# Attention-weighted 3x3 convolution and spectral pole mixing over 32 images

A Trainium2 kernel in raw Bass, and a series of changes to it. Each change is traced through the code, then its result is given.

The kernel runs in phases that share SBUF by scope: `statistics_phase` computes group statistics, attention weights and pole tables, `wave_phase` convolves each sample from split fp16 rows and sends its spectrum to `coef` in DRAM, `mixing_phase` updates `coef` in place over 32 groups of 8 rows, and `inverse_phase` transforms back and writes `out`. Each phase is one `nc.Block` in which the engines follow their own instruction streams and are ordered only by named semaphores. `Chain.link` attaches an increment to an instruction and makes the same engine wait for it, so linked steps run strictly one after another. In `wave_phase` the rows of `x` arrive in six chunks in the two halves of `raw_x`, paced by `normed`. In `mixing_phase` the buffers `S[0]` and `S[1]` first hold setup tables and are then cleared to serve as the two alternating targets of `empty`.

## The inputs

The reference program's inputs, by name, type and shape:

~~~text
x: float32 [32, 16, 256, 256]
L0_conv_weight: float32 [4, 16, 16, 3, 3]
L0_conv_attn_w1: float32 [4, 16]
L0_conv_attn_b1: float32 [4]
L0_conv_attn_w2: float32 [4, 4]
L0_conv_attn_b2: float32 [4]
L1_conv_ty: float32 [1, 256]
L1_conv_tx: float32 [1, 256]
L1_conv_weights_pole1: complex64 [16, 16, 4]
L1_conv_weights_pole2: complex64 [16, 16, 4]
L1_conv_weights_residue: complex64 [16, 16, 4, 4]
~~~

## The kernel

This version passes the check below. Parts that the changes do not touch are left out, as marked.

~~~python
from contextlib import ExitStack
import numpy as np
import concourse.bass as bass
from concourse import mybir
B, C, H, W = 32, 16, 256, 256
KE = 4
HID = C // 4
NG = 8
M = 4
P = 128
PIX = H * W
EPS = 1e-5
NPAR = KE + 7
PI2 = 6.283185307179586
RI, RO = 8, 6
NJ = -(-H // RO)
NO = RO * C
XP = W + 2
JB = 5
CHUNK = 8
CHUNKS = [(a, min(a + CHUNK, NJ)) for a in range(0, NJ, CHUNK)]
F32 = mybir.dt.float32
F16 = mybir.dt.float16
PIX_SCALE = 64.0
W_TOP = 1024.0
TABLE_TOP = 16384.0
ALU = mybir.AluOpType
ACT = mybir.ActivationFunctionType
AX = mybir.AxisListType
CONST = {}
# ... lines 31 to 39 left out
NCONST = _at
ORDERED = np.r_[np.arange(0, 128, 2), np.arange(1, 128, 2)]
# ... lines 42 to 100 left out
class Chain:
    def __init__(self, eng, sem, per=None):
        self.eng, self.sem, self.base, self.n, self.per = eng, sem, 0, 0, per
    def sample(self, n):
# ... lines 105 to 107 left out
    def link(self, ins):
        self.n += 1
        ins.then_inc(self.sem, 1)
        self.eng.wait_ge(self.sem, self.base + self.n)
    def close(self):
        assert self.n == self.per, (self.n, self.per)
RING = 3
SPAN = 2
assert 5 * SPAN == B // RING
class PoleScratch:
    def __init__(self, nc, ctx):
        new = lambda name, shape: ctx.enter_context(nc.sbuf_tensor(name, shape, F32))
# ... lines 120 to 156 left out
def statistics_phase(nc, io, keep, const):
    with ExitStack() as ctx:
        ring = [ctx.enter_context(nc.sbuf_tensor(f"x_in{r}", [P, PIX * C // P], F32)) for r in range(RING)]
        stats = ctx.enter_context(nc.sbuf_tensor("stats0", [P, 16, 6], F32))
        pause = ctx.enter_context(nc.sbuf_tensor("pause", [P, 1], F32))
        mv_one = ctx.enter_context(nc.sbuf_tensor("mv_one", [P, 2], F32))
        mv = ctx.enter_context(nc.sbuf_tensor("mv", [P, 2, B], F32))
        msq = ctx.enter_context(nc.sbuf_tensor("msq", [P, B], F32))
        spread = ctx.enter_context(nc.sbuf_tensor("spread", [P, B, NG], F32))
        gstat = ctx.enter_context(nc.sbuf_tensor("gstat", [P, 3, B], F32))
        grstd = ctx.enter_context(nc.sbuf_tensor("grstd", [P, B], F32))
        pooled = ctx.enter_context(nc.sbuf_tensor("pooled", [P, B], F32))
        w1T = ctx.enter_context(nc.sbuf_tensor("w1T", [C, HID], F32))
        b1 = ctx.enter_context(nc.sbuf_tensor("b1", [HID, 1], F32))
        w2b = ctx.enter_context(nc.sbuf_tensor("w2b", [HID + 1, KE], F32))
        hid = ctx.enter_context(nc.sbuf_tensor("hid", [HID + 1, B], F32))
        att = ctx.enter_context(nc.sbuf_tensor("att", [B, KE], F32))
        att_e = ctx.enter_context(nc.sbuf_tensor("att_e", [B, KE], F32))
        att_1 = ctx.enter_context(nc.sbuf_tensor("att_1", [B, 4], F32))
        att_d = ctx.enter_context(nc.sbuf_tensor("att_d", [B, B, KE], F32))
        psG = ctx.enter_context(nc.psum_tensor("psG", [P, 512], F32))
        psH = ctx.enter_context(nc.psum_tensor("psH", [P, 512], F32))
        psL = ctx.enter_context(nc.psum_tensor("psL", [P, 512], F32))
        psA = ctx.enter_context(nc.psum_tensor("psA", [P, 512], F32))
        sem = lambda name: ctx.enter_context(nc.semaphore(name))
        const_in, small_in, x_in, x_used = sem("const_in"), sem("small_in"), [sem(f"x_in_{r}") for r in range(RING)], sem("x_used")
        top = ctx.enter_context(nc.sbuf_tensor("top", [P, 6], F32))
# ... lines 184 to 189 left out
        w0, om = (ctx.enter_context(nc.sbuf_tensor(a, b, F32)) for a, b in (("w0", [P, 2]), ("om", [P, 2, 4])))
# ... lines 191 to 193 left out
        def _(sp):
# ... lines 195 to 200 left out
            xs = io["x"].rearrange("b c (q h) w -> b (c q) (h w)", q=8)
            def load(b, r):
                sp.dma_start(ring[r][:], xs[bass.ds(b, 1)].rearrange("o p n -> (o p) n")).then_inc(x_in[r], 16)
            for r in range(RING):
# ... lines 205 to 328 left out
        def _(pe):
            pe.wait_ge(const_in, 16)
            pe.wait_ge(grouped, 1)
            pe.matmul(psG[:, 0:2 * B], cst(const, "group_mean"), mv[:].rearrange("p a b -> p (a b)"), start=True, stop=True)
            pe.matmul(psG[:, 2 * B:3 * B], cst(const, "chan_mean"), mv[:, 0], start=True, stop=True)
            pe.matmul(psA[:, 0:B * NG], cst(const, "ones"), spread[:].rearrange("p b g -> p (b g)"), start=True, stop=True).then_inc(pooled_ok, 1)
            pe.wait_ge(grouped, 2)
            pe.wait_ge(small_in, 16 * (4 + RI))
            pe.matmul(psH[0:HID, 0:B], w1T[:], pooled[0:C, :], start=True, stop=True).then_inc(hid_raw, 1)
            pe.wait_ge(hid_ok, 2)
            pe.matmul(psL[0:B, 0:KE], hid[:], w2b[:], start=True, stop=True).then_inc(logits, 1)
            pe.wait_ge(att_ok, 1)
            pe.wait_ge(params, 1)
            pe.matmul(psA[:, 256:256 + B * KE], cst(const, "ones")[0:B, :], att_d[:].rearrange("p b k -> p (b k)"), start=True, stop=True).then_inc(att_all, 1)
        @block.gpsimd
        def _(pool):
            pl = Chain(pool, pool_chain).link
            pool.wait_ge(const_in, 16)
            pool.wait_ge(om_ok, 2)
            pool.wait_ge(lam_in, 32)
            for k in range(4):
                axis, t = divmod(k, 2)
                if t == 0:
                    pole_parts(pool, pl, tables[axis], pole)
                for sign in range(2):
                    num, rec = pole.nums[k % 2][:, sign], pole.recs[k % 2][:, sign]
                    pl(pool.tensor_scalar(num, pole.li[:], om[:, axis, 2 * t + sign:2 * t + sign + 1], None, ALU.subtract))
                    pl(pool.tensor_tensor(rec, num, num, ALU.mult))
                    pl(pool.tensor_tensor(rec, rec, pole.sq[:], ALU.add))
                pool.sem_inc(below, 1)
                if t == 1:
                    for h in range(2):
                        pool.wait_ge(above, 2 * axis + h + 1)
                        pole_basis(pool, pl, const, ("freq_y", "freq_x")[axis], h, pole, tables[axis])
            pool.wait_ge(top_own, 1)
            nc.gpsimd.partition_all_reduce(top[:, 4:5], top[:, 3:4], P, bass.bass_isa.ReduceOp.max).then_inc(top_all, 1)
        @block.scalar
        def _(act):
            act.wait_ge(shifted, 1)
            act.activation(gstat[:, 2], gstat[:, 1], ACT.Sqrt).then_inc(rooted, 1)
            act.wait_ge(shifted, 2)
            act.activation(att_e[:], att[:], ACT.Exp).then_inc(expd, 1)
GROUPS = [(JB * g, min(JB * g + JB, NJ)) for g in range(-(-NJ // JB))]
NGR = len(GROUPS)
LAG_Y, LAG_E, LAG_M = 4, 6, 7
SUM_AT = 2
def spectral_order():
    order = []
    for k in range(NG + LAG_M):
# ... lines 378 to 385 left out
        if 0 <= k - LAG_M < NG:
            order.append(("pole_x", k - LAG_M, 0))
    return order
ORDER = spectral_order()
FILL = {}
for _step in ORDER:
    if _step[0] in ("wave_y", "pole_y"):
        FILL[_step] = len(FILL)
FILLS = len(FILL)
PAIRS = NGR + NG
assert PAIRS % 2 == 1 and FILLS % 2 == 0
def chunk_of(j):
    return [c for c, (a, b) in enumerate(CHUNKS) if a <= j < b][0]
def sample_of(ap, n):
    return ap[bass.ds(n, 1)]
def for_samples(eng, body):
    with eng.Fori(0, B - 3, 2) as it:
        for s in range(2):
            body(it + s, s, False)
    for s in range(2):
        body(B - 2 + s, s, s == 1)
def wave_phase(nc, io, keep, const):
    with ExitStack() as ctx:
        sb = lambda name, shape: ctx.enter_context(nc.sbuf_tensor(name, shape, F32))
        Xs = [ctx.enter_context(nc.sbuf_tensor(f"X{r}", [P, NJ, XP], F16)) for r in range(2)]
        raw_x = sb("raw_x", [P, 2, CHUNK, W])
        U = [sb(f"U{r}", [P, 8192]) for r in range(2)]
        tab_y, tab_x = keep["tab_y"], keep["tab_x"]
        Wm = sb("Wm", [P, 2, C, 64])
        wraw = sb("wraw", [P, C * M, 2])
        cur = sb("cur", [P, NPAR])
        wb = sb("wb", [P, 3, NO])
        ws = [ctx.enter_context(nc.sbuf_tensor(f"ws{r}", [P, 3, NO], F16)) for r in range(2)]
# ... lines 419 to 421 left out
        F = sb("F", [P, 2 * P])
# ... lines 423 to 428 left out
        r2 = sb("r2", [P, NG])
        psV = ctx.enter_context(nc.psum_tensor("psV", [P, 2, 2, 512], F32))
        psC = ctx.enter_context(nc.psum_tensor("psC", [P, 2, 512], F32))
        psM = ctx.enter_context(nc.psum_tensor("psM", [P, 512], F32))
        psS = ctx.enter_context(nc.psum_tensor("psS", [P, 512], F32))
        sem = lambda name: ctx.enter_context(nc.semaphore(name))
        table_in, rows_in = sem("table_in"), sem("rows_in")
        cleared = sem("x_cleared")
        x_in = [sem(f"xc_in{c}") for c in range(len(CHUNKS))]
        high_ok, wm_ok = sem("high_ok"), sem("wm_ok")
        values, z_sum, half_ok = sem("values"), sem("z_sum"), sem("half_ok")
        normed, weights = sem("normed"), sem("weights")
        v_filled, v_emptied, c_filled, c_emptied = sem("v_filled"), sem("v_emptied"), sem("c_filled"), sem("c_emptied")
        chain, own, mean_ok = sem("chain1"), sem("own1"), sem("mean_ok")
        part_stats, stat_sum, var_ok, rooted, scale_ok, z_fixed = (sem(s) for s in ("part_stats", "stat_sum", "var_ok", "rooted1", "scale_ok", "z_fixed"))
        m_filled, m_used, g_ok, r_done, rr_ok, rr_stored, c_stored = (sem(s) for s in ("m_filled", "m_used", "g_ok", "r_done", "rr_ok", "rr_stored", "c_stored"))
        block = ctx.enter_context(nc.Block())
        Yv = lambda s: U[s][:].rearrange("p (h o y) -> p h o y", h=2, o=C)
        Zv = lambda s: U[1 - s][:].rearrange("p (h i k) -> p h i k", h=2, i=C)
        Cv = lambda s: U[s][:].rearrange("p (t i k) -> p t i k", t=2, i=C)
        dft_x = cst(const, "dft_x").rearrange("p (h k) -> p h k", h=2)
        dft_y = cst(const, "dft_y").rearrange("p (h k) -> p h k", h=2)
        mean128 = sb("mean128", [P, P])
        halves = sb("halves", [P, 2, 512])
        @block.sync
        def _(sp):
            sp.wait_ge(cleared, 2)
            def load(n, first, end):
                for c, (j0, j1) in list(enumerate(CHUNKS))[first:end]:
                    sp.wait_ge(normed, len(CHUNKS) * n + c + 1)
                    for dy in range(RI):
                        a = max(j0, 1) if dy == 0 else j0
                        b = min(j1, NJ - 1) if RO * (NJ - 1) - 1 + dy >= H else j1
                        row = RO * a - 1 + dy
                        src = sample_of(io["x"], n)[:, :, row:row + RO * (b - a - 1) + 1:RO, :].rearrange("o c j w -> (o c) j w")
                        sp.dma_start(raw_x[dy * C:(dy + 1) * C, c % 2, a - j0:b - j0], src).then_inc(x_in[c], 16)
            load(0, 0, 2)
            wr = wraw[:].rearrange("p (i m) c -> p i m c", i=C)
            for c in range(2):
                for q in range(M):
                    for p in range(M):
                        a = c * 64 + q * 16
                        sp.dma_start(wr[a:a + 16, :, p], io["res"][:, :, p, q].rearrange("i k c -> k i c")).then_inc(table_in, 16)
            load(0, 2, len(CHUNKS))
            for c in range(2):
                for p in range(M):
                    a = c * 64 + p * 16
                    for r, name in enumerate(("p1", "p2")):
                        sp.dma_start(keep["lam"][r][a:a + 16], io[name][:, :, p, :]).then_inc(rows_in, 16)
                    for m in range(M):
                        sp.dma_start(keep["res_rows"][a:a + 16, :, m], io["res"][:, :, m, p]).then_inc(rows_in, 16)
            def body(n, s, last):
                if not last:
                    load(n + 1, 0, 2)
                sp.wait_ge(rr_ok, n + 1)
                sp.dma_start(sample_of(io["rbd"], n).rearrange("o p m -> (o p) m"), rr[:]).then_inc(rr_stored, 16)
                if not last:
                    load(n + 1, 2, len(CHUNKS))
                for t in range(2):
                    sp.wait_ge(c_emptied, FILLS * n + 2 + FILL["wave_y", NG - 1, t] + 1)
                    dst = sample_of(io["coef"], n)[:, t * P:(t + 1) * P].rearrange("o p i k -> (o p) (i k)")
                    sp.dma_start(dst, U[s][:, 4096 * t:4096 * (t + 1)]).then_inc(c_stored, 16)
            for_samples(sp, body)
            sp.wait_ge(rr_ok, B + 1)
            sp.dma_start(io["rbd"][B], rr[:]).then_inc(rr_stored, 16)
            sp.wait_ge(rows_in, 16 * 2 * M * (2 + M))
            sp.wait_ge(rr_stored, 16 + 16 * (B + 1))
            sp.wait_ge(c_stored, 32 + 32 * B)
        @block.vector
        def _(dve):
            dve.memset(raw_x[:, 0, 0:1], 0.0).then_inc(cleared, 1)
            dve.memset(raw_x[:, (len(CHUNKS) - 1) % 2, (NJ - 1) % CHUNK:(NJ - 1) % CHUNK + 1], 0.0).then_inc(cleared, 1)
            for a in (0, W + 1):
                dve.memset(Xs[0][:, :, a:a + 1], 0.0).then_inc(cleared, 1)
                dve.memset(Xs[1][:, :, a:a + 1], 0.0).then_inc(cleared, 1)
            dve.sem_inc(normed, 2)
            dve.sem_inc(rr_stored, 16)
# ... lines 506 to 524 left out
            def body(n, s, last):
# ... lines 526 to 528 left out
                Y, Z = Yv(s), Zv(s)
                def wave_x(g):
# ... lines 531 to 534 left out
                    slot = (s + q) % 2
                    for h, op in enumerate((ALU.add, ALU.subtract)):
                        out = Z[:, h, 2 * g:2 * g + 2].rearrange("p i k -> p (i k)")
                        ins = dve.tensor_tensor(out, psV[:, slot, 0], halves[:, slot], op)
# ... lines 539 to 542 left out
                def take_mean(g):
                    dve.wait_ge(z_sum, NG * n + g + 1)
                    z0 = Z[:, 0, 2 * g:2 * g + 2, 0]
                    dve.tensor_scalar(z0, z0, sm[:, 4, g:g + 1], None, ALU.add).then_inc(z_fixed, 1)
                for q, (j0, j1) in enumerate(GROUPS):
                    rows = min(RO * j1, H) - RO * j0
                    slot = (s + q) % 2
                    dve.wait_ge(half_ok, PAIRS * n + q + 1)
                    if q == 0 and not last:
                        take_values(n + 1)
                    for h, op in enumerate((ALU.add, ALU.subtract)):
                        ins = dve.tensor_tensor(Y[:, h, :, RO * j0:RO * j0 + rows].rearrange("p o y -> p y o"),
                                                psV[:, slot, 0, 0:rows * C].rearrange("p (y o) -> p y o", o=C),
# ... lines 556 to 605 left out
                if not last:
                    prepare(n + 1)
                dve.wait_ge(wm_ok, 2)
                for q in range(4):
                    dve.wait_ge(m_filled, 4 * n + q + 1)
# ... lines 611 to 635 left out
        def _(pool):
            def rest(n, c):
                j0, j1 = CHUNKS[c]
                pool.wait_ge(high_ok, len(CHUNKS) * n + c + 1)
                pool.tensor_tensor(Xs[1][:, j0:j1, 1:W + 1], raw_x[:, c % 2, 0:j1 - j0], Xs[0][:, j0:j1, 1:W + 1], ALU.subtract).then_inc(normed, 1)
            for c in range(len(CHUNKS)):
                rest(0, c)
            pool.wait_ge(table_in, 16 * 2 * M * M)
            for comp in range(2):
                pool.tensor_tensor(Wm[:, comp].rearrange("p i (m k) -> p (i m) k", m=M),
                                   wraw[:, :, comp:comp + 1].broadcast_to([P, C * M, 16]),
                                   cst(const, "same16").rearrange("p (o k) -> p o k", o=1).broadcast_to([P, C * M, 16]), ALU.mult).then_inc(wm_ok, 1)
            def body(n, s, last):
                if not last:
                    for c in range(len(CHUNKS)):
                        rest(n + 1, c)
            for_samples(pool, body)
        @block.tensor
        def _(pe):
            pe.wait_ge(cleared, 6)
            pe.wait_ge(g_ok, 1)
            def pole_result(n):
# ... lines 658 to 660 left out
            def body(n, s, last):
                Y, Z, Cc = Yv(s), Zv(s), Cv(s)
                pe.wait_ge(weights, n + 1)
                for q, (j0, j1) in enumerate(GROUPS):
                    pe.wait_ge(v_emptied, PAIRS * n + q + 1)
                    for h in range(2):
                        out = psV[:, (s + q) % 2, h]
                        for j in range(j0, j1):
                            if h == 0 and any(j == a for a, _b in CHUNKS):
                                pe.wait_ge(normed, 2 + len(CHUNKS) * n + chunk_of(j) + 1)
                            for t, (xr, wr) in enumerate((x, w) for x, w in ((0, 0), (0, 1), (1, 0))):
                                for dx in range(3):
# ... lines 673 to 726 left out
        def _(act):
# ... lines 728 to 730 left out
            def norm(n, c, part):
# ... lines 732 to 746 left out
                if part:
                    ins.then_inc(high_ok, 1)
            for c in range(len(CHUNKS)):
                for part in range(2):
                    norm(0, c, part)
# ... lines 752 to 754 left out
            def body(n, s, last):
                Cc = Cv(s)
                for q, (j0, j1) in enumerate(GROUPS):
                    half(n, s, q, (j1 - j0) * NO)
                    if not last and ("rows", q, 0) in NORM_AFTER:
# ... lines 760 to 782 left out
def chunk_end(c):
    return (CHUNKS[c][1] - 1) // JB + 1
NORM_AFTER = tuple(("rows", q, 0) for q in range(3, 7)) + tuple(("wave_y", g, 1) for g in range(NG))
assert len(NORM_AFTER) == 2 * len(CHUNKS) and all(3 + 2 * c >= chunk_end(c) - 1 for c in range(2))
PRE_LINKS = 6
DVE_LINKS = 29
KG = 8
NGRP = 256 // KG
UB = 32
NU = P // UB
HEADS = 8
PAD = 32
def pole_sums(dve, link, const, axis, w0, rw, lam, s, even, odd, swapped):
    n = C * 129
    t = [x[:, 0:n] for x in s]
    v = lambda x: x.rearrange("p (k b) -> p k b", k=C)
    ramp = cst(const, "ramp").rearrange("p (s b) -> p s b", s=2)
    link(dve.tensor_scalar(rw[:], ramp, w0[:, axis:axis + 1], None, ALU.mult))
    re = lam[:, :, 0:1].broadcast_to([P, C, 129])
    im = lam[:, :, 1:2].broadcast_to([P, C, 129])
    link(dve.tensor_tensor(v(t[4]), re, re, ALU.mult))
    for sign in range(2):
        num, rec = t[2 * sign], t[2 * sign + 1]
        w = rw[:, sign:sign + 1, :].broadcast_to([P, C, 129])
        link(dve.tensor_tensor(v(num), im, w, ALU.subtract))
        link(dve.tensor_tensor(rec, num, num, ALU.mult))
        link(dve.tensor_tensor(rec, rec, t[4], ALU.add))
        link(dve.reciprocal(rec, rec))
        link(dve.tensor_tensor(num, num, rec, ALU.mult))
    m0, m1 = cst(const, "half")[:, 0:1], cst(const, "half")[:, 1:2]
    for out, op in ((even, ALU.add), (odd, ALU.subtract)):
        link(dve.tensor_tensor(t[4], t[1], t[3], op))
        link(dve.tensor_tensor(v(t[4]), v(t[4]), re, ALU.mult))
        link(dve.tensor_tensor(t[5], t[0], t[2], op))
        if swapped and out is odd:
            link(dve.tensor_scalar(t[4], t[4], m1, None, ALU.mult))
            link(dve.scalar_tensor_tensor(out=out, in0=t[5], scalar=m0, in1=t[4], op0=ALU.mult, op1=ALU.subtract))
        elif swapped:
            link(dve.tensor_scalar(t[5], t[5], m1, None, ALU.mult))
            link(dve.tensor_scalar(t[4], t[4], m0, None, ALU.mult))
            link(dve.tensor_tensor(t[5], t[5], t[4], ALU.add))
            link(dve.tensor_scalar(out, t[5], -1.0, None, ALU.mult))
        else:
            link(dve.tensor_scalar(t[4], t[4], m0, None, ALU.mult))
            link(dve.scalar_tensor_tensor(out=out, in0=t[5], scalar=m1, in1=t[4], op0=ALU.mult, op1=ALU.subtract))
def mixing_phase(nc, io, keep):
    with ExitStack() as ctx:
        sb = lambda name, shape: ctx.enter_context(nc.sbuf_tensor(name, shape, F32))
        Dp = [sb(f"D{r}", [P, B * 256 + 192]) for r in range(2)]
        S = [sb(f"S{r}", [P, UB, 2, P]) for r in range(2)]
        R = [sb(f"R{r}", [P, UB, 2, B]) for r in range(2)]
        raw = sb("raw", [P, UB, 2, B])
        sb16 = lambda name, shape: ctx.enter_context(nc.sbuf_tensor(name, shape, F16))
        A16 = [sb16(f"A16_{r}", [P, 2, C, 129]) for r in range(2)]
        T16 = sb16("T16", [P, 2, C * P * 2])
        D = [t[:, 0:B * 256].rearrange("p (n l) -> p n l", n=B) for t in Dp]
        def columns(s, u, b0, n, streams=2):
            if streams == 2:
                return D[s].rearrange("p n (h c b) -> p h b c n", h=2, c=2)[:, u // 2, UB * (u % 2) + b0:UB * (u % 2) + b0 + n]
            start = 128 * (u // 2) + UB * (u % 2) + b0
            v = Dp[s][:, start:start + B * 256].rearrange("p (n l) -> p n l", n=B)[:, :, 0:192]
            return v.rearrange("p n (c o) -> p c n o", c=3)[:, :, :, 0]
        bd = sb16("bd", [P, 2, 2, C, P])
        const = sb("const2", [P, SMALL[1] - SMALL[0]])
        lam = keep["lam"]
        same_neg = sb("same_neg", [P, 16])
        same = sb16("same", [P, 2, 16])
# ... lines 850 to 853 left out
        psG = ctx.enter_context(nc.psum_tensor("psG2", [P, 4, 512], F32))
        psX = ctx.enter_context(nc.psum_tensor("psX", [P, 4, 512], F32))
        sem = lambda name: ctx.enter_context(nc.semaphore(name))
        const_in, chain, rows_ok, t_filled, t_ok, s_clear = (sem(x) for x in ("const_in2", "chain2", "rows_ok", "t_filled", "t_ok", "s_clear"))
        d_in = [ctx.enter_context(nc.semaphore(f"d_in{r}")) for r in range(2)]
        d_stored, bd_ok, s_filled, s_act, s_dve = (sem(x) for x in ("d_stored", "bd_ok", "s_filled", "s_act", "s_dve"))
        turned, raw_ok, mixed, m_emptied, minus_ok, stdp_ok = (sem(x) for x in ("turned", "raw_ok", "mixed", "m_emptied", "minus_ok", "stdp_ok"))
        own_x, all_x, own_y, all_y, back_ok = (sem(x) for x in ("own_x", "all_x", "own_y", "all_y", "back_ok"))
        scaled = sem("scaled")
        block = ctx.enter_context(nc.Block())
        c_ = lambda name: cst_small(const, name)
# ... lines 865 to 867 left out
        Be, Bo = flat(S[0], 0, n129), flat(S[0], n129, n129)
        wq = keep["res_rows"][:].rearrange("p k m c -> p (k m c)")
        xs = [flat(S[0], 2 * n129 + 128 + 64 * r, 64) for r in range(3)]
        lhs = [flat(S[1], 2048 * r, 2048) for r in range(2)]
        T32 = flat(S[1], 4096, C * P * 2)
        T = T32.rearrange("p (k b q) -> p k b q", k=C, q=2)
# ... lines 874 to 878 left out
        def _(sp):
            sp.dma_start(const[:], io["const"][:, SMALL[0]:SMALL[1]]).then_inc(const_in, 16)
            sp.wait_ge(stdp_ok, 1)
            src = io["coef"].rearrange("b (g r) i l -> g (r i) b l", r=KG)
            def load(g, s):
                sp.dma_start(D[s], src[bass.ds(g, 1)].rearrange("o p b l -> (o p) b l")).then_inc(d_in[s], 16)
            load(0, 0)
            load(1, 1)
            def body(g, s, more):
                sp.wait_ge(m_emptied, 4 + 4 * NU * (g + 1))
                sp.dma_start(src[bass.ds(g, 1)].rearrange("o p b l -> (o p) b l"), D[s]).then_inc(d_stored, 16)
                sp.wait_ge(d_stored, 16 * (g + 1))
                if more:
                    load(g + 2, s)
            with sp.Fori(0, NGRP - 3, 2) as it:
                for s in range(2):
                    body(it + s, s, True)
            for s in range(2):
                body(NGRP - 2 + s, s, False)
# ... lines 898 to 906 left out
        def _(dve):
# ... lines 908 to 911 left out
            link(dve.tensor_scalar(w0[:], w0[:], PI2 / 256, None, ALU.mult))
            pole_sums(dve, link, {"small": const}, 1, w0, rw, lam[1], scratch, Be, Bo, False)
            m0, m1 = c_("half")[:, 0:1], c_("half")[:, 1:2]
            wr, wi = (wq.rearrange("p (n c) -> p n c", c=2)[:, :, r] for r in range(2))
            link(dve.tensor_scalar(xs[2], wi, m1, None, ALU.mult))
            link(dve.scalar_tensor_tensor(out=xs[0], in0=wr, scalar=m0, in1=xs[2], op0=ALU.mult, op1=ALU.subtract))
            link(dve.tensor_scalar(xs[2], wr, m1, None, ALU.mult))
            link(dve.scalar_tensor_tensor(out=xs[1], in0=wi, scalar=m0, in1=xs[2], op0=ALU.mult, op1=ALU.add))
            link(dve.tensor_scalar(xs[2], xs[1], -1.0, None, ALU.mult))
            link(dve.tensor_scalar(same_neg[:], c_("same16"), -1.0, None, ALU.mult))
            link(dve.tensor_copy(same[:, 0], c_("same16")))
            link(dve.tensor_copy(same[:, 1], same_neg[:]))
            on_channel = c_("same16").rearrange("p (a o i) -> p a o i", a=1, o=1)
            for r, parts in enumerate(((xs[0], xs[1]), (xs[2], xs[0]))):
                for c, x in enumerate(parts):
                    out = lhs[r].rearrange("p (k c m i) -> p c k m i", k=C, c=2, m=M)[:, c]
                    ins = dve.tensor_tensor(out, x.rearrange("p (k m o) -> p k m o", k=C, o=1).broadcast_to([P, C, M, 16]),
                                            on_channel.broadcast_to([P, C, M, 16]), ALU.mult)
            ins.then_inc(rows_ok, 1)
            pole_sums(dve, link, {"small": const}, 0, w0, rw, lam[0], scratch, A32[0], A32[1], True)
            def largest(parts, out, tmp):
                for r, x in enumerate(parts):
                    for sign, op in enumerate((ALU.max, ALU.min)):
                        link(dve.tensor_reduce(tmp if r + sign else out, x.rearrange("p k b -> p b k"), AX.X, op))
                        if sign:
                            link(dve.tensor_scalar(tmp, tmp, -1.0, None, ALU.mult))
                        if r + sign:
                            link(dve.tensor_tensor(out, out, tmp, ALU.max))
                return dve.tensor_scalar(out, out, 1e-30, None, ALU.max)
            def split(x, scale, high, low):
                link(dve.tensor_tensor(x, x, scale, ALU.mult))
                link(dve.tensor_copy(high, x))
                link(dve.tensor_tensor(low, x, high, ALU.subtract))
            largest([x.rearrange("p (k b) -> p k b", k=C) for x in A32], most_y[:, 0], most_y[:, 1]).then_inc(own_y, 1)
            dve.wait_ge(t_ok, C)
            largest([T[:, :, :, q] for q in range(2)], most_x[:, 0], most_x[:, 1]).then_inc(own_x, 1)
            dve.wait_ge(all_y, 1)
# ... lines 949 to 964 left out
            split(v(T32), most_x[:, 0].rearrange("p (a b o) -> p a b o", a=1, o=1).broadcast_to([P, C, P, 2]), v(T16[:, 0]), v(T16[:, 1]))
            for r in range(2):
                link(dve.memset(Dp[r][:, B * 256:], 0.0))
            kv = raw[:].rearrange("p a b c -> p (a b c)")[:, 0:B * NG].rearrange("p (b g) -> p b g", g=NG)
            link(dve.tensor_tensor(kv, keep["std2"][:], c_("keep8").rearrange("p (o g) -> p o g", o=1).broadcast_to([P, B, NG]), ALU.mult))
            dve.tensor_reduce(stdp[:], kv, AX.X, ALU.add).then_inc(stdp_ok, 1)
            def band(g):
                first = isinstance(g, int) and g == 0
                for part in range(2):
                    v = bd[:, part].rearrange("p s k (a c i) -> p s c k a i", a=4, c=2)
                    for sign, tabs in enumerate(((0, 1), (1, 0))):
                        for cs, r in enumerate(tabs):
                            mk = same[:, 1 if sign == 1 and cs == 0 else 0].rearrange("p (a o i) -> p a o i", a=1, o=1)
                            src = A16[r][:, part]
                            sv = src[:, :, bass.ds(g * 4, 4)].rearrange("p k (a o) -> p k a o", o=1)
                            out = v[:, sign, cs]
                            ins = dve.tensor_tensor(out, sv.broadcast_to([P, C, 4, 16]), mk.broadcast_to([P, C, 4, 16]), ALU.mult)
                            if first and sign == 1 and cs == 1:
                                link(ins)
                                ins = dve.tensor_tensor(out[:, :, 0], src[:, :, 128:129].broadcast_to([P, C, 16]),
                                                        same[:, 0:1].broadcast_to([P, C, 16]), ALU.mult)
                ins.then_inc(bd_ok, 1)
            def empty(U, s):
                empty_straight(dve, dve.tensor_copy, U, s, 2, (2, 3), s_dve)
                empty_straight(dve, dve.tensor_copy, U, s, 3, (0, 1, 2, 3), s_dve)
            band(0)
            dve.sem_inc(s_dve, 2)
            dve.sem_inc(m_emptied, 4)
            dve.wait_ge(s_clear, 1)
            empty(0, 0)
            dve.wait_ge(s_clear, 2)
            def body(g, s, last):
                dve.tensor_copy(back_g[:, s:s + 1], back_y[:, bass.ds(g, 1)]).then_inc(back_ok, 1)
                for u in range(NU):
                    U = g * NU + u
                    if not (last and u == NU - 1):
                        empty(U + 1, (u + 1) % 2)
                    if u == 0:
                        dve.wait_ge(back_ok, g + 1)
                    if u == NU - 2 and not last:
                        band(g + 1)
                    dve.wait_ge(raw_ok, U + 1)
                    for f in range(4):
                        dve.wait_ge(mixed, 8 + 4 * U + f + 1)
                        at = UB * u + HEADS * f
                        pf = psX[:, f].rearrange("p (b n) -> p b n", b=HEADS)
                        dve.scalar_tensor_tensor(out=pf, in0=pf, scalar=back_g[:, s:s + 1], op0=ALU.mult, op1=ALU.mult,
                                                 in1=back_x[:, at:at + HEADS].rearrange("p (b o) -> p b o", o=1).broadcast_to([P, HEADS, 2 * B])).then_inc(scaled, 1)
                    for f in range(4):
                        dve.wait_ge(scaled, 4 * U + f + 1)
                        dve.tensor_tensor(columns(s, u, HEADS * f, HEADS), psX[:, f].rearrange("p (b c n) -> p b c n", b=HEADS, c=2),
                                          raw[:, HEADS * f:HEADS * f + HEADS], ALU.add).then_inc(m_emptied, 1)
            for_samples(dve, body)
        @block.scalar
        def _(act):
            act.wait_ge(const_in, 16)
            act.activation(minus[:], c_("half")[:, 0:1], ACT.Identity, bias=c_("minus_one"), scale=0.0).then_inc(minus_ok, 1)
            for k in range(C):
# ... lines 1023 to 1026 left out
                act.wait_ge(minus_ok, k + 2)
                act.activation(T[:, k, 0:1, 1], b[:, P:P + 1], ACT.Identity, scale=0.25).then_inc(t_ok, 1)
            act.sem_inc(s_act, 3)
            def empty(U, s):
                copy = lambda out, in_: act.activation(out, in_, ACT.Identity)
                empty_straight(act, copy, U, s, 0, (0, 1, 2, 3), s_act)
                empty_straight(act, copy, U, s, 1, (0, 1, 2, 3), s_act)
                empty_straight(act, copy, U, s, 2, (0, 1), s_act)
            act.wait_ge(s_clear, 1)
            empty(0, 0)
            act.wait_ge(s_clear, 2)
            def body(g, s, last):
                for u in range(NU):
                    if not (last and u == NU - 1):
                        empty(g * NU + u + 1, (u + 1) % 2)
            for_samples(act, body)
        @block.gpsimd
        def _(pool):
            pool.sem_inc(mixed, 8)
            pool.wait_ge(own_y, 1)
            nc.gpsimd.partition_all_reduce(most_y[:, 1], most_y[:, 0], P, bass.bass_isa.ReduceOp.max).then_inc(all_y, 1)
            pool.wait_ge(own_x, 1)
            nc.gpsimd.partition_all_reduce(most_x[:, 1], most_x[:, 0], P, bass.bass_isa.ReduceOp.max).then_inc(all_x, 1)
            pool.wait_ge(t_ok, C)
            pool.memset(S[0][:], 0.0).then_inc(s_clear, 1)
            pool.wait_ge(minus_ok, 1)
            pool.wait_ge(stdp_ok, 1)
            pool.memset(S[1][:], 0.0).then_inc(s_clear, 1)
            def turn(g, u, s):
                U = g * NU + u
                v = columns(s, u, 0, UB)
                if u == 0:
                    pool.wait_ge(d_in[s], 8 * (g - s) + 16)
                pool.wait_ge(mixed, 4 * U + 4)
# ... lines 1061 to 1063 left out
            def body(g, s, last):
                for u in range(NU):
                    U = g * NU + u
                    pool.wait_ge(m_emptied, 4 * U + 4)
                    pool.tensor_tensor(raw[:], columns(s, u, 0, UB), stdp[:].rearrange("p (a o n) -> p a o n", a=1, o=1).broadcast_to([P, UB, 2, B]),
                                       ALU.mult).then_inc(raw_ok, 1)
                    if u < NU - 1:
                        turn(g, u + 1, s)
                    elif not last:
                        turn(g + 1, 0, 1 - s)
            for_samples(pool, body)
        @block.tensor
        def _(pe):
            pe.wait_ge(rows_ok, 1)
            for k in range(C):
                if k >= 4:
                    pe.wait_ge(t_ok, k - 3)
                pe.matmul(psG[:, k % 4, 0:129], lhs[0][:, P * k:P * (k + 1)], Be[:, 129 * k:129 * (k + 1)], start=True, stop=True)
                pe.matmul(psG[:, k % 4, 256:256 + P], lhs[1][:, P * k:P * (k + 1)], Bo[:, 129 * k:129 * k + P], start=True, stop=True).then_inc(t_filled, 1)
            pe.wait_ge(t_ok, C)
            def coefficients(g, u):
                U = g * NU + u
                if u == 0:
                    pe.wait_ge(bd_ok, g + 1)
                for f in range(4):
# ... lines 1089 to 1092 left out
                    for k in range(8):
                        kk = 8 * (f % 2) + k
                        at = (kk * P + UB * u) * 2
                        for t, (b, x) in enumerate(((0, 0), (0, 1), (1, 0))):
                            mm = pe.matmul(psG[:, f, 64 * k:64 * k + 64], bd[:, b, f // 2, kk], T16[:, x, at:at + 64], start=(t == 0), stop=(t == 2))
                    mm.then_inc(s_filled, 1)
            coefficients(0, 0)
            def body(g, s, last):
                for u in range(NU):
                    U = g * NU + u
# ... lines 1103 to 1127 left out
def inverse_phase(nc, io, keep):
    with ExitStack() as ctx:
        sb = lambda name, shape: ctx.enter_context(nc.sbuf_tensor(name, shape, F32))
        G = [sb(f"G{r}", [P, 2, C, 256]) for r in range(2)]
# ... lines 1132 to 1134 left out
        O = [sb(f"O{r}", [P, 4, 2, W]) for r in range(4)]
# ... lines 1136 to 1141 left out
        psT = ctx.enter_context(nc.psum_tensor("psT3", [P, 2, 512], F32))
        psA = ctx.enter_context(nc.psum_tensor("psA3", [P, 4, 512], F32))
        psB = ctx.enter_context(nc.psum_tensor("psB3", [P, 2, 512], F32))
        sem = lambda name: ctx.enter_context(nc.semaphore(name))
        tin, chain, own, arg_ok, fun_ok, e_ok = (sem(x) for x in ("tin3", "chain3", "own3", "arg_ok", "fun_ok", "e_ok"))
        g_in = [ctx.enter_context(nc.semaphore(f"g_in{r}")) for r in range(2)]
        stored = [ctx.enter_context(nc.semaphore(f"stored{q}")) for q in range(4)]
        ha_ok, hb_ok, t_filled, t_emptied, a_filled, a_emptied, b_filled, b_emptied = (sem(x) for x in ("ha_ok", "hb_ok", "t3_filled", "t3_emptied", "a_filled", "a_emptied", "b_filled", "b_emptied"))
        block = ctx.enter_context(nc.Block())
        TF = C * W // 512
# ... lines 1152 to 1154 left out
        def _(sp):
# ... lines 1156 to 1161 left out
            sp.wait_ge(e_ok, 2)
            def load(n, s):
                src = sample_of(io["coef"], n).rearrange("o (t p) i k -> (o t) p (i k)", t=2)
                for t in range(2):
                    sp.dma_start(G[s][:, t].rearrange("p i k -> p (i k)"), src[t]).then_inc(g_in[s], 16)
                sp.dma_start(Rt[s][:], sample_of(io["rbd"], n + 1).rearrange("o p m -> (o p) m")).then_inc(g_in[s], 16)
            load(0, 0)
            def body(n, s, last):
                if not last:
                    sp.wait_ge(a_filled, C * n)
                    load(n + 1, 1 - s)
                for q in range(4):
                    sp.wait_ge(b_emptied, 2 + C * n + 4 * q + 4)
                    dst = sample_of(io["out"], n)[:, 4 * q:4 * q + 4].rearrange("o c (h p) x -> p (o c) h x", h=2)
                    sp.dma_start(dst, O[q][:]).then_inc(stored[q], 16)
# ... lines 1177 to 1190 left out
        def _(dve):
# ... lines 1192 to 1197 left out
            for ax in range(2):
# ... lines 1199 to 1206 left out
                link(dve.tensor_scalar(arg, arg, 0.4999999, -0.4999999, ALU.min, ALU.max))
                dve.tensor_tensor(v(mag), lam[ax][:, :, 0:1].broadcast_to([P, C, 256]), time, ALU.mult).then_inc(arg_ok, 1)
            for ax in range(2):
                dve.wait_ge(fun_ok, ax + 1)
# ... lines 1211 to 1217 left out
            def body(n, s, last):
                dve.wait_ge(b_emptied, C * n + 2)
                ins = dve.tensor_copy(bt[:].rearrange("p (o g) -> p o g", o=1), keep["bias"][:, bass.ds(n, 1), :])
                ins.then_inc(own, 1)
                dve.wait_ge(own, n + 1)
                for k in range(C + LAG_B):
                    if k < C:
                        dve.wait_ge(ha_ok, C * n + k + 1)
                        even, odd = psA[:, k % 4].rearrange("p (t h y) -> p h t y", t=2, h=2)[:, 0], ha[:, k % 4]
                        dve.tensor_tensor(Zr[:, k % 4, :, 0:P], even, odd, ALU.add)
                        dve.tensor_tensor(Zr[:, k % 4, :, P:2 * P], even, odd, ALU.subtract).then_inc(a_emptied, 1)
                    i = k - LAG_B
                    if i < 0:
                        continue
                    if i % 4 == 0:
                        dve.wait_ge(stored[i // 4], 16 * n + 16)
                    dve.wait_ge(hb_ok, C * n + i + 1)
                    even, odd = psB[:, i % 2].rearrange("p (t h x) -> p h t x", t=2, h=2)[:, 0], hb[:, i % 2]
                    mean = bt[:, i // 2:i // 2 + 1]
                    out = O[i // 4][:, i % 4]
                    dve.scalar_tensor_tensor(out=out[:, :, 0:P], in0=even, scalar=mean, in1=odd, op0=ALU.add, op1=ALU.add)
                    dve.scalar_tensor_tensor(out=out[:, :, P:2 * P], in0=even, scalar=mean, in1=odd, op0=ALU.add,
                                             op1=ALU.subtract).then_inc(b_emptied, 1)
            for_samples(dve, body)
        @block.scalar
        def _(act):
            act.sem_inc(t_emptied, 2)
            for ax in range(2):
                act.wait_ge(arg_ok, ax + 1)
                act.activation(scr[2 * ax], scr[2 * ax], ACT.Sin, scale=PI2)
            for ax in range(2):
                act.activation(scr[2 * ax + 1], scr[2 * ax + 1], ACT.Exp).then_inc(fun_ok, 1)
            def body(n, s, last):
                tm = Tm[:].rearrange("p i x -> p (i x)")
                for j in range(TF):
                    act.wait_ge(t_filled, TF * n + j + 1)
                    act.activation(tm[:, 512 * j:512 * j + 512], psT[:, j % 2], ACT.Identity).then_inc(t_emptied, 1)
                for k in range(C + LAG_B):
                    if k < C:
                        act.wait_ge(a_filled, C * n + k + 1)
                        act.activation(ha[:, k % 4], psA[:, k % 4].rearrange("p (t h y) -> p h t y", t=2, h=2)[:, 1], ACT.Identity).then_inc(ha_ok, 1)
                    i = k - LAG_B
                    if i >= 0:
                        act.wait_ge(b_filled, C * n + i + 1)
                        act.activation(hb[:, i % 2], psB[:, i % 2].rearrange("p (t h x) -> p h t x", t=2, h=2)[:, 1], ACT.Identity).then_inc(hb_ok, 1)
            for_samples(act, body)
# ... lines 1264 to 1293 left out
LAG_B = 2
ROUND = 12582912.0
SMALL = (CONST["half"][0], CONST["keep8"][1])
# ... lines 1297 to 1303 left out
def build(nc, *args):
    io = dict(zip(("x", "cw", "w1", "b1", "w2", "b2", "ty", "tx", "p1", "p2", "res", "const", "coef", "rbd", "out"), args))
    with ExitStack() as ctx:
        keep = {name: ctx.enter_context(nc.sbuf_tensor(name, [P, B, NG], F32))
                for name in ("bias",
                             "std2")}
        keep["lam"] = [ctx.enter_context(nc.sbuf_tensor(f"lam{r}", [P, C, 2], F32)) for r in range(2)]
        keep["res_rows"] = ctx.enter_context(nc.sbuf_tensor("res_rows", [P, C, M, 2], F32))
        keep["tyx"] = ctx.enter_context(nc.sbuf_tensor("tyx", [P, 2, 2], F32))
        with ExitStack() as front:
            sb = lambda name, shape: front.enter_context(nc.sbuf_tensor(name, shape, F32))
# ... lines 1315 to 1319 left out
            with ExitStack() as first:
                keep["cw"] = first.enter_context(nc.sbuf_tensor("cw", [P, KE * C, 9], F32))
# ... lines 1322 to 1325 left out
_IN = (("x", "x"), ("L0_conv_weight", "cw"), ("L0_conv_attn_w1", "w1"), ("L0_conv_attn_b1", "b1"), ("L0_conv_attn_w2", "w2"),
       ("L0_conv_attn_b2", "b2"), ("L1_conv_ty", "ty"), ("L1_conv_tx", "tx"), ("L1_conv_weights_pole1", "p1"),
       ("L1_conv_weights_pole2", "p2"), ("L1_conv_weights_residue", "res"))
def kernel(**inputs):
# ... lines 1330 to 1339 left out
    for k, a in arrays.items():
        args.append(nc.dram_tensor(k, a.shape, F32, kind="ExternalInput").ap())
    args.append(nc.dram_tensor("coef", (B, 256, C, 256), F32).ap())
    args.append(nc.dram_tensor("rbd", (B + 1, P, P), F32).ap())
    args.append(nc.dram_tensor("out_0", (B, C, H, W), F32, kind="ExternalOutput").ap())
# ... lines 1345 to 1348 left out
~~~

## The check

Each version is built for the chip and then run in the instruction-level simulator with its race detector on. The run must end, and the outputs must be finite and agree with the reference within bounds. A version can fail by a data race (a PSUM bank conflict among them), a semaphore race, a deadlock, NaN or inf, wrong values, a read of memory that it has not written, or a refusal by the build. The simulator fills memory that was never written with NaN and refuses most reads of bytes that still belong to an earlier tile.

## Change 1, to the kernel above

~~~diff
--- before.py
+++ after.py
@@ -452,6 +452,12 @@
         halves = sb("halves", [P, 2, 512])
         @block.sync
         def _(sp):
+            wr = wraw[:].rearrange("p (i m) c -> p i m c", i=C)
+            for c in range(2):
+                for q in range(M):
+                    for p in range(M):
+                        a = c * 64 + q * 16
+                        sp.dma_start(wr[a:a + 16, :, p], io["res"][:, :, p, q].rearrange("i k c -> k i c")).then_inc(table_in, 16)
             sp.wait_ge(cleared, 2)
             def load(n, first, end):
                 for c, (j0, j1) in list(enumerate(CHUNKS))[first:end]:
@@ -462,14 +468,7 @@
                         row = RO * a - 1 + dy
                         src = sample_of(io["x"], n)[:, :, row:row + RO * (b - a - 1) + 1:RO, :].rearrange("o c j w -> (o c) j w")
                         sp.dma_start(raw_x[dy * C:(dy + 1) * C, c % 2, a - j0:b - j0], src).then_inc(x_in[c], 16)
-            load(0, 0, 2)
-            wr = wraw[:].rearrange("p (i m) c -> p i m c", i=C)
-            for c in range(2):
-                for q in range(M):
-                    for p in range(M):
-                        a = c * 64 + q * 16
-                        sp.dma_start(wr[a:a + 16, :, p], io["res"][:, :, p, q].rearrange("i k c -> k i c")).then_inc(table_in, 16)
-            load(0, 2, len(CHUNKS))
+            load(0, 0, len(CHUNKS))
             for c in range(2):
                 for p in range(M):
                     a = c * 64 + p * 16
@@ -968,6 +967,8 @@
             kv = raw[:].rearrange("p a b c -> p (a b c)")[:, 0:B * NG].rearrange("p (b g) -> p b g", g=NG)
             link(dve.tensor_tensor(kv, keep["std2"][:], c_("keep8").rearrange("p (o g) -> p o g", o=1).broadcast_to([P, B, NG]), ALU.mult))
             dve.tensor_reduce(stdp[:], kv, AX.X, ALU.add).then_inc(stdp_ok, 1)
+            dve.memset(S[0][:], 0.0)
+            dve.memset(S[1][:], 0.0).then_inc(s_clear, 1)
             def band(g):
                 first = isinstance(g, int) and g == 0
                 for part in range(2):
@@ -990,9 +991,7 @@
             band(0)
             dve.sem_inc(s_dve, 2)
             dve.sem_inc(m_emptied, 4)
-            dve.wait_ge(s_clear, 1)
             empty(0, 0)
-            dve.wait_ge(s_clear, 2)
             def body(g, s, last):
                 dve.tensor_copy(back_g[:, s:s + 1], back_y[:, bass.ds(g, 1)]).then_inc(back_ok, 1)
                 for u in range(NU):
@@ -1034,7 +1033,6 @@
                 empty_straight(act, copy, U, s, 2, (0, 1), s_act)
             act.wait_ge(s_clear, 1)
             empty(0, 0)
-            act.wait_ge(s_clear, 2)
             def body(g, s, last):
                 for u in range(NU):
                     if not (last and u == NU - 1):
@@ -1047,11 +1045,8 @@
             nc.gpsimd.partition_all_reduce(most_y[:, 1], most_y[:, 0], P, bass.bass_isa.ReduceOp.max).then_inc(all_y, 1)
             pool.wait_ge(own_x, 1)
             nc.gpsimd.partition_all_reduce(most_x[:, 1], most_x[:, 0], P, bass.bass_isa.ReduceOp.max).then_inc(all_x, 1)
-            pool.wait_ge(t_ok, C)
-            pool.memset(S[0][:], 0.0).then_inc(s_clear, 1)
             pool.wait_ge(minus_ok, 1)
             pool.wait_ge(stdp_ok, 1)
-            pool.memset(S[1][:], 0.0).then_inc(s_clear, 1)
             def turn(g, u, s):
                 U = g * NU + u
                 v = columns(s, u, 0, UB)
~~~

The change issues the `wraw` loads ahead of the `cleared` wait and all first `raw_x` loads, and moves the clearing of `S[0]` and `S[1]` from `pool` to `dve` under one `s_clear` increment. Two things are to be checked: whether every access to the tables laid over `S` precedes the new memsets, and whether both memsets finish before either engine's `empty` writes `S`.

`Be`, `Bo` and `xs` are views of `S[0]`; `lhs` and `T32` are views of `S[1]`. `dve` fills the first four, `pe` reads `Be`, `Bo` and `lhs` in 16 rounds, and `act` writes `T`, raising `t_ok` once per `k`. `pe` raises `t_filled` with each round's last matmul, and in the kernel above the `pool` memset over `Be` and `Bo` passes behind `pool.wait_ge(t_ok, C)`, so a count of 16 stands behind all the matmuls. `dve.wait_ge(t_ok, C)` takes all 16, and `split(v(T32), ...` then waits out every step through `link`. The memsets come later in `dve`'s stream, so every table access is over.

`dve.memset(S[0][:], 0.0)` carries no increment; the `S[1]` memset behind it raises `s_clear`. The Trainium skill's PSUM page calls VectorE's queue strict FIFO and says an engine-attached increment fires on completion, so a count of 1 covers both. `act.wait_ge(s_clear, 1)` precedes `act`'s `empty(0, 0)`, and `dve`'s own follows both memsets in its queue and the two later steps of `band(0)` that `link` waits out. One increment meets the one remaining threshold. The 32 `wraw` loads still give the 512 that `pool` awaits.

Verdict: it passes the check.

Result: the version passed the check.

## Change 2, on top of change 1

~~~diff
--- before.py
+++ after.py
@@ -799,12 +799,12 @@
     link(dve.tensor_scalar(rw[:], ramp, w0[:, axis:axis + 1], None, ALU.mult))
     re = lam[:, :, 0:1].broadcast_to([P, C, 129])
     im = lam[:, :, 1:2].broadcast_to([P, C, 129])
-    link(dve.tensor_tensor(v(t[4]), re, re, ALU.mult))
     for sign in range(2):
         num, rec = t[2 * sign], t[2 * sign + 1]
         w = rw[:, sign:sign + 1, :].broadcast_to([P, C, 129])
         link(dve.tensor_tensor(v(num), im, w, ALU.subtract))
         link(dve.tensor_tensor(rec, num, num, ALU.mult))
+        link(dve.tensor_tensor(v(t[4]), re, re, ALU.mult))
         link(dve.tensor_tensor(rec, rec, t[4], ALU.add))
         link(dve.reciprocal(rec, rec))
         link(dve.tensor_tensor(num, num, rec, ALU.mult))
@@ -818,12 +818,14 @@
             link(dve.scalar_tensor_tensor(out=out, in0=t[5], scalar=m0, in1=t[4], op0=ALU.mult, op1=ALU.subtract))
         elif swapped:
             link(dve.tensor_scalar(t[5], t[5], m1, None, ALU.mult))
-            link(dve.tensor_scalar(t[4], t[4], m0, None, ALU.mult))
-            link(dve.tensor_tensor(t[5], t[5], t[4], ALU.add))
+            link(dve.tensor_tensor(t[5], t[5], v_mask(dve, link, t[4], m0), ALU.add))
             link(dve.tensor_scalar(out, t[5], -1.0, None, ALU.mult))
         else:
             link(dve.tensor_scalar(t[4], t[4], m0, None, ALU.mult))
             link(dve.scalar_tensor_tensor(out=out, in0=t[5], scalar=m1, in1=t[4], op0=ALU.mult, op1=ALU.subtract))
+def v_mask(dve, link, t, m):
+    link(dve.tensor_scalar(t, t, m, None, ALU.mult))
+    return t
 def mixing_phase(nc, io, keep):
     with ExitStack() as ctx:
         sb = lambda name, shape: ctx.enter_context(nc.sbuf_tensor(name, shape, F32))
~~~

The change computes the square of `re` into `t[4]` inside the sign loop of `pole_sums`, and moves one mask multiplication of `t[4]` into a helper, `v_mask`. Two things are to be checked: whether `t[4]` holds the finished square at each addition into `rec`, and whether the multiplication in `v_mask` is issued and waited for before the addition into `t[5]` reads `t[4]`.

Within the sign loop, `num` and `rec` are `t[0]`, `t[1]` for sign 0 and `t[2]`, `t[3]` for sign 1, so no step between the square and the addition overwrites `t[4]`. The square is issued as `link(dve.tensor_tensor(v(t[4]), re, re, ALU.mult))`, and `link` adds an increment and makes `dve` wait for it before `rec` plus `t[4]` is issued. At sign 1 the square is written again from the same `re`; the sign 0 addition that read `t[4]` was itself linked and has completed. The loop now makes 12 links instead of 10 plus one ahead of it. `self.n` counts them while the kernel is built, so each wait keeps its own number.

In the `swapped` branch, `v_mask(dve, link, t[4], m0)` is an argument of `dve.tensor_tensor`. Python evaluates arguments before the call, so the multiplication and its `link` wait enter `dve`'s stream first. `v_mask` returns the same view `t[4]`, and `t[5]` was linked one line earlier. The addition reads finished operands in both places.

Verdict: it passes the check.

Result: the version passed the check.

## Change 3, to the kernel above

~~~diff
--- before.py
+++ after.py
@@ -432,10 +432,10 @@
         psM = ctx.enter_context(nc.psum_tensor("psM", [P, 512], F32))
         psS = ctx.enter_context(nc.psum_tensor("psS", [P, 512], F32))
         sem = lambda name: ctx.enter_context(nc.semaphore(name))
-        table_in, rows_in = sem("table_in"), sem("rows_in")
+        table_in = sem("table_in")
         cleared = sem("x_cleared")
         x_in = [sem(f"xc_in{c}") for c in range(len(CHUNKS))]
-        high_ok, wm_ok = sem("high_ok"), sem("wm_ok")
+        high_ok, x_clear, wm_ok = sem("high_ok"), sem("x_clear"), sem("wm_ok")
         values, z_sum, half_ok = sem("values"), sem("z_sum"), sem("half_ok")
         normed, weights = sem("normed"), sem("weights")
         v_filled, v_emptied, c_filled, c_emptied = sem("v_filled"), sem("v_emptied"), sem("c_filled"), sem("c_emptied")
@@ -452,7 +452,13 @@
         halves = sb("halves", [P, 2, 512])
         @block.sync
         def _(sp):
-            sp.wait_ge(cleared, 2)
+            wr = wraw[:].rearrange("p (i m) c -> p i m c", i=C)
+            for c in range(2):
+                for q in range(M):
+                    for p in range(M):
+                        a = c * 64 + q * 16
+                        sp.dma_start(wr[a:a + 16, :, p], io["res"][:, :, p, q].rearrange("i k c -> k i c")).then_inc(table_in, 16)
+            sp.wait_ge(cleared, 1)
             def load(n, first, end):
                 for c, (j0, j1) in list(enumerate(CHUNKS))[first:end]:
                     sp.wait_ge(normed, len(CHUNKS) * n + c + 1)
@@ -462,21 +468,7 @@
                         row = RO * a - 1 + dy
                         src = sample_of(io["x"], n)[:, :, row:row + RO * (b - a - 1) + 1:RO, :].rearrange("o c j w -> (o c) j w")
                         sp.dma_start(raw_x[dy * C:(dy + 1) * C, c % 2, a - j0:b - j0], src).then_inc(x_in[c], 16)
-            load(0, 0, 2)
-            wr = wraw[:].rearrange("p (i m) c -> p i m c", i=C)
-            for c in range(2):
-                for q in range(M):
-                    for p in range(M):
-                        a = c * 64 + q * 16
-                        sp.dma_start(wr[a:a + 16, :, p], io["res"][:, :, p, q].rearrange("i k c -> k i c")).then_inc(table_in, 16)
-            load(0, 2, len(CHUNKS))
-            for c in range(2):
-                for p in range(M):
-                    a = c * 64 + p * 16
-                    for r, name in enumerate(("p1", "p2")):
-                        sp.dma_start(keep["lam"][r][a:a + 16], io[name][:, :, p, :]).then_inc(rows_in, 16)
-                    for m in range(M):
-                        sp.dma_start(keep["res_rows"][a:a + 16, :, m], io["res"][:, :, m, p]).then_inc(rows_in, 16)
+            load(0, 0, len(CHUNKS))
             def body(n, s, last):
                 if not last:
                     load(n + 1, 0, 2)
@@ -491,7 +483,6 @@
             for_samples(sp, body)
             sp.wait_ge(rr_ok, B + 1)
             sp.dma_start(io["rbd"][B], rr[:]).then_inc(rr_stored, 16)
-            sp.wait_ge(rows_in, 16 * 2 * M * (2 + M))
             sp.wait_ge(rr_stored, 16 + 16 * (B + 1))
             sp.wait_ge(c_stored, 32 + 32 * B)
         @block.vector
~~~

The change issues the `wraw` loads first, lowers the sync wait on `cleared` from 2 to 1, removes the `lam` and `res_rows` loads with `rows_in`, and declares `x_clear`. Two things are to be checked: whether both `raw_x` memsets complete before any load writes the bytes they cover, and whether `keep["lam"]` and `keep["res_rows"]` hold their rows when `mixing_phase` reads them.

`dve` clears two pieces of `raw_x`, each memset adding 1 to `cleared`: `raw_x[:, 0, 0:1]`, then half (6 - 1) % 2 = 1 at slot 42 % 8 = 2. `sp.wait_ge(cleared, 1)` covers the first alone. The load of chunk 1 at `dy` = 0 writes `raw_x[0:16, 1, 0:8]`, which contains slot 2. Its other wait is `normed` at 2, met by `dve.sem_inc(normed, 2)`, a standalone instruction after the memsets. The Trainium skill's PSUM page says that such a sequencer increment waits only for the dispatch of earlier instructions, so it proves no completion. The second memset and the chunk 1 load write the same bytes unordered: a data race on `raw_x`, in which a late memset can erase a loaded row.

The removed loop issued 2 x 4 x (2 + 4) = 48 DMAs into `keep["lam"]` and `keep["res_rows"]`. `mixing_phase` still reads `lam[1]`, `lam[0]` and `wq`, so the rows this phase supplied are missing, a second fault. It is met later, since `mixing_phase` follows `wave_phase` and the collision stands at the latter's first loads.

Verdict: it fails with a data race.

Result: the version failed with a data race.

~~~text
RaceCondition: Single-core race (core 0)
WRITE(raw_x) without proper synchronization with prior op WRITE(raw_x) which is DVE instruction #735, but this WRITE is only synchronized with DVE instructions through #734. The current op is SDMA packets on HWDGE queue of SP (qSPDynamicHW) engines 0,1,2,3,4,5,6,7,8,9,10,11,12,13,14,15 (#89 on engine 0).
Prior Instruction I-1928 : DVE Memset out=[dt.float32@raw_x_set+2560:[[4096, 128], [1, 256]]] mode=Const constant=0  update:S[x_cleared]++1
Current Instruction I-1244 :  SP DMACopy wait:S[normed]>=2 out=[dt.float32@raw_x_set+2048:[[4096, 16], [256, 8], [1, 256]]] in=[dt.float32@in_x_set+12032:[[65536, 16], [1536, 8], [1, 256]]] queue=qSPDynamicHW mode=Copy oob_is_err=True cce_op=AluOpType.bypass single_packet=False ant_dge_precooked=True  update:S[xc_in1]+=16
~~~
